# A change to a kernel

A Trainium2 kernel in raw Bass. Each change is traced through the code before it is run; then its result is given, and at the end why.

## The inputs

The reference program's inputs, by name, type and shape:

~~~text
x: float32 [1, 2048, 256]
ctx_1024: float32 [1, 1601, 256]
_lenS2: int32 [1]
L0_xattn_ln_g: float32 [256]
L0_xattn_ln_b: float32 [256]
L0_xattn_Wq: float32 [256, 1024]
L0_xattn_bq: float32 [1024]
L0_xattn_Wk: float32 [256, 1024]
L0_xattn_bk: float32 [1024]
L0_xattn_Wv: float32 [256, 1024]
L0_xattn_bv: float32 [1024]
L0_xattn_Wo: float32 [1024, 256]
L0_xattn_bo: float32 [256]
L0_ffn_gate_w: float32 [8, 256]
L0_ffn_w1: float32 [8, 512, 256]
L0_ffn_w2: float32 [8, 256, 512]
L0_ffn_w3: float32 [8, 512, 256]
~~~

## The kernel

This version passes the check below. Parts that the changes do not touch are left out, as marked.

~~~python
from contextlib import ExitStack
import concourse.bass as bass
from concourse import mybir
P = 128
F32 = mybir.dt.float32
BF16 = mybir.dt.bfloat16
I32 = mybir.dt.int32
U32 = mybir.dt.uint32
ALU = mybir.AluOpType
ACT = mybir.ActivationFunctionType
AX_X = mybir.AxisListType.X
S, D, H, HD = 2048, 256, 16, 64
L = 1601
E, FF = 8, 512
EPS = 1e-5
DT = D // P
KT = -(-L // P)
LP = KT * P
ST = S // P
PAIRS = H // 2
QC = 512
CH = S // QC
QT = QC // P
VW = 2 * HD + 1
BLOCKS = 2 * CH
LAG = 2
PRING = 4
QK_UNITS = 8
FT = FF // P
WC = 2 * DT * FF + FT * D
# ... lines 31 to 36 stand in the diff
class Plan:
    def __init__(self, kt):
        self.kt = kt
        self.gsize = [2] * (kt // 2) + [1] * (kt % 2)
        self.groups = len(self.gsize)
# ... lines 42 to 45 left out
        self.units = QK_UNITS + self.v_units
# ... lines 47 to 63 left out
    def parts_of(self, s):
        i, m = divmod(s, self.groups)
        ahead, at = (2, m - self.groups + 2) if m >= self.groups - 2 else (1, m + 2)
# ... lines 67 to 96 left out
def need(eng, sem, index, per, count, least=0):
    if isinstance(index, int):
        if per * index + count > 0:
            eng.wait_ge(sem, per * index + count)
    else:
        assert per * least + count > 0
# ... lines 103 to 108 stand in the diff
    with ExitStack() as whole:
        def sem(name):
            return whole.enter_context(nc.semaphore(name))
        def maker(stack):
            def sb(name, shape, dt=F32):
                return stack.enter_context(nc.sbuf_tensor(name, shape, dt))
# ... lines 115 to 117 left out
        sb, _ = maker(whole)
# ... lines 119 to 121 left out
        ident_b = sb("ident_b", [P, P], BF16)
        eps_col = sb("eps_col", [P, 1])
# ... lines 124 to 146 stand in the diff
        experts(nc, sem, maker, locals())
def prepare(nc, sem, maker, have):
    x, ctx_in, length, g, b = (have[k] for k in ("x", "ctx_in", "length", "g", "b"))
    rope, keypos, consts, cst = (have[k] for k in ("rope", "keypos", "consts", "cst"))
    zeros = have["zeros"]
    wo, bo, w_pairs, b_pairs, bv_cols, wo32, bob = (have[k] for k in (
        "wo", "bo", "w_pairs", "b_pairs", "bv_cols", "wo32", "bob"))
    w32, w_hi, w_lo, bqk, w_loaded, w_hi_made, w_lo_made = (have[k] for k in (
        "w32", "w_hi", "w_lo", "bqk", "w_loaded", "w_hi_made", "w_lo_made"))
    XH, XL, CHI, CLO, ropeq, ropek, invalid, validc, ident_b, eps_col, ident = (have[k] for k in (
        "XH", "XL", "CHI", "CLO", "ropeq", "ropek", "invalid", "validc", "ident_b", "eps_col", "ident"))
    NT = KT + ST
    with ExitStack() as ctx:
        sb, pb = maker(ctx)
# ... lines 161 to 169 left out
        GN = 4
        groups = [(r, t, min(t + GN, z)) for r, (a, z) in enumerate(rounds) for t in range(a, z, GN)]
        NG = len(groups)
        C_GROUPS = sum(r == 0 for r, _, _ in groups)
        stats = sb("stats", [P, NG, GN, 6])
        mv = sb("mv", [P, NG, GN, 2])
        std = sb("std", [P, NG, GN])
        rstd = sb("rstd", [P, NG, GN])
# ... lines 178 to 191 left out
        wo_loaded, bias_ready = sem("wo_loaded"), sem("bias_ready")
# ... lines 193 to 211 left out
        with nc.Block() as block:
# ... lines 213 to 348 left out
            def _(pool):
# ... lines 350 to 355 left out
                pool.tensor_tensor(w_lo[:], w32[:], w_hi[:], ALU.subtract).then_inc(w_lo_made, 1)
            @block.tensor
            def _(pe):
# ... lines 359 to 370 left out
                J = H * HD // P
# ... lines 372 to 374 left out
                ins.then_inc(bias_ready, 1)
def attend(nc, sem, maker, have):
    XH, XL, CHI, CLO, ropeq, ropek, invalid, validc, ident_b = (have[k] for k in (
        "XH", "XL", "CHI", "CLO", "ropeq", "ropek", "invalid", "validc", "ident_b"))
    w_pairs, b_pairs, o_dram = (have[k] for k in ("w_pairs", "b_pairs", "o_dram"))
    w32, w_hi, w_lo, bqk, w_loaded, w_hi_made, w_lo_made = (have[k] for k in (
        "w32", "w_hi", "w_lo", "bqk", "w_loaded", "w_hi_made", "w_lo_made"))
# ... lines 382 to 387 stand in the diff
        Q2 = [sb(f"Q2_{a}", [HD + 1, S], BF16) for a in range(2)]
# ... lines 389 to 396 stand in the diff
        by_cos = sb("by_cos", [P, 2, QC])
# ... lines 398 to 412 left out
        pj_ready = sem("pj_ready")
        pj_read_act = sem("pj_read_act")
        swapped = [sem(f"swapped{i}") for i in range(4)]
        cos_done, sin_done, sum_made, turn_done = sem("cos_done"), sem("sin_done"), sem("sum_made"), sem("turn_done")
        key0_made = sem("key0_made")
        qk_hi_made, qk_lo_made = sem("qk_hi_made"), sem("qk_lo_made")
        v_hi_made, v_lo_made = sem("v_hi_made"), sem("v_lo_made")
        q_loaded = [sem("q_loaded0"), sem("q_loaded1")]
        k_loaded = [sem("k_loaded0"), sem("k_loaded1")]
# ... lines 422 to 441 left out
        with nc.Block() as block:
            @block.tensor
            def _(pe):
                def program(pl):
                    def project(pair, u, least=0):
# ... lines 447 to 454 left out
                        if u < QK_UNITS:
                            kind, cols, n = pl.unit_block(u)
                            hi, lo = ((XH, XL), (CHI, CLO))[kind]
                            steps = [(w, z, d) for d in range(DT) for w, z in ((w_hi, hi), (w_hi, lo), (w_lo, hi))]
# ... lines 459 to 741 left out
            def _(pool):
                def program(pl):
# ... lines 744 to 779 left out
                    def slot(p, s, last):
# ... lines 781 to 802 left out
                    pool.tensor_copy(wo_hi[:], wo32[:]).then_inc(wo_hi_made, 1)
                    pool.wait_ge(wo_hi_made, 1)
                    pool.tensor_tensor(wo_lo[:], wo32[:], wo_hi[:], ALU.subtract)
                    for s in range(LAG):
                        slot(0, s, False)
                    body(pair, pool)
                for_key_count(pool, length, program)
# ... lines 810 to 815 stand in the diff
                        for h in range(2):
# ... lines 817 to 819 left out
                    def load_q(pair, a):
                        need(sp, qk_lo_made, pair, QK_UNITS, 4, 0 if isinstance(pair, int) else 1)
                        r = slice(a * HD, (a + 1) * HD)
                        sp.dma_start(Q1[a][0:HD, :], next_hi[0][r, :]).then_inc(q_loaded[a], 16)
                        sp.dma_start(Q1[a][HD:P, :], next_hi[0][r, :]).then_inc(q_loaded[a], 16)
                        sp.dma_start(Q2[a][0:HD, :], next_lo[0][r, :]).then_inc(q_loaded[a], 16)
                    def load_k(pair, a):
# ... lines 827 to 829 left out
                        sp.dma_start(K1[a][0:HD, 0:n], next_hi[1][r, 0:n]).then_inc(k_loaded[a], 16)
                        sp.dma_start(K1[a][HD:P, 0:n], next_lo[1][r, 0:n]).then_inc(k_loaded[a], 16)
                        sp.dma_start(K2[a][0:HD, 0:n], next_hi[1][r, 0:n]).then_inc(k_loaded[a], 16)
# ... lines 833 to 835 left out
                    def clear(p, k):
                        n = p * PAIR_CLEARS + k
                        if k < PAIR_CLEARS and n < CLEARS:
                            sp.dma_start(x_slots[n * P:(n + 1) * P, :], zeros[:]).then_inc(zeroed, 16)
                    def store(p, i):
                        a, c = set_of(i)
                        need(sp, o_made, p, BLOCKS, i + 1 + 2)
                        rows = o_dram[c * QC:(c + 1) * QC, :].rearrange("(t p) d -> p t d", p=P)
                        sp.dma_start(rows[:, :, bass.ds(p * P + a * HD, HD)], o_out[:, i % 2, :, :]).then_inc(o_stored[i % 2], 16)
                    def pair(p, last):
# ... lines 846 to 851 stand in the diff
                                if s == pl.hook_slot(u):
# ... lines 853 to 877 left out
                    for i in range(2):
                        sp.wait_ge(o_stored[i], 16 + 16 * PAIRS * BLOCKS // 2)
                for_key_count(sp, length, program)
def experts(nc, sem, maker, have):
    x, gate, w_exp, o_dram, out, wo_hi, wo_lo, bob = (have[k] for k in (
# ... lines 883 to 894 stand in the diff
        top = sb("top", [P, 4, QT])
        ew = sb("ew", [P, 4, QT])
        chosen = sb("chosen", [P, ST, E], BF16)
        before_b = sb("before_b", [P, P], BF16)
        ones_b = sb("ones_b", [P, P], BF16)
# ... lines 900 to 906 left out
        slot = sb("slot", [P, 2, ST], U32)
        first_low = sb("first_low", [P, 2, QT])
        ew_part = sb("ew_part", [P, 4, QT])
        high_weight = sb("high_weight", [P, ST])
# ... lines 911 to 916 left out
        row_f = sb("row_f", [1, 3, MT])
        tile_row = sb("tile_row", [1, MT], I32)
        x1_stored = sem("x1_stored")
        high_weighted, high_weights_set = sem("high_weighted"), sem("high_weights_set")
        scattered_low, scattered_high = sem("scattered_low"), sem("scattered_high")
        owner_made = sem("owner_made")
        project_out(nc, sem, maker, locals())
        mixture(nc, sem, maker, locals())
def project_out(nc, sem, maker, have):
    x, gate, o_dram, ident, eps_col, x1, yrows, logits, cst, out, x1_stored = (have[k] for k in (
        "x", "gate", "o_dram", "ident", "eps_col", "x1", "yrows", "logits", "cst", "out", "x1_stored"))
    rank8, x_slots, zeroed = (have[k] for k in ("rank8", "x_slots", "zeroed"))
    g8, pick, top, ew, chosen, before_b, ones_b, region, count, filled, tiles, tri = (have[k] for k in (
        "g8", "pick", "top", "ew", "chosen", "before_b", "ones_b", "region", "count", "filled", "tiles", "tri"))
    slot_of, slot_f, slot, first_low, ew_part, high_weight, ended, skipped, owner_f, owner = (have[k] for k in (
        "slot_of", "slot_f", "slot", "first_low", "ew_part", "high_weight", "ended", "skipped", "owner_f", "owner"))
    scatter_f, scatters, row_f, tile_row = (have[k] for k in ("scatter_f", "scatters", "row_f", "tile_row"))
    high_weighted, high_weights_set, scattered_low, scattered_high, owner_made = (have[k] for k in (
        "high_weighted", "high_weights_set", "scattered_low", "scattered_high", "owner_made"))
    at = P + KT + E
    rows_before = cst[:, at:at + P]
    experts_before = cst[:, at + P:at + P + E * E]
    multiples = cst[:, at + P + E * E:at + P + E * E + ST]
# ... lines 940 to 952 stand in the diff
        stats = sb("stats2", [P, 2, 6])
# ... lines 954 to 994 stand in the diff
                                 x1[:, c * QT:(c + 1) * QT, :]).then_inc(x1_stored, 16)
            @block.scalar
            def _(act):
                def load_x(c):
                    act.dma_start(x1[:, c * QT:(c + 1) * QT, :],
# ... lines 1000 to 1012 stand in the diff
                        act.wait_ge(ot_ready, t + 1)
                        if t >= 2:
                            act.wait_ge(wp_ready, t - 1)
                        act.activation(OH[:, t % 2, :, :], ot[t % 2][:].rearrange("p b k c -> p (b k) c"), ACT.Copy).then_inc(oh_made, 1)
                    t = step - 2
                    if 0 <= t < ST:
                        act.wait_ge(mv_made, t + 1)
                        act.activation(std[:, t % 2:t % 2 + 1], mv[:, t % 2, 1:2], ACT.Sqrt, bias=eps_col[:]).then_inc(sd_made, 1)
                    t = step - 4
                    if 0 <= t < ST:
                        act.wait_ge(yt_ready, t + 1)
# ... lines 1024 to 1042 stand in the diff
                def scatter_low(c):
                    if c == 0:
# ... lines 1045 to 1051 stand in the diff
                def scatter_high(c):
                    pool.wait_ge(scattered_low, 16 * QT * (c + 1))
                    pool.wait_ge(high_weighted, c + 1)
                    pool.tensor_copy(row_weights[:, batch(c)], high_weight[:, batch(c)]).then_inc(high_weights_set, 1)
                    pool.wait_ge(high_weights_set, c + 1)
# ... lines 1057 to 1076 stand in the diff
                def then(ins):
                    chain[0] += 1
                    ins.then_inc(picked, 1)
                    dve.wait_ge(picked, chain[0])
                def choose(c):
                    ranks = rank8.unsqueeze(1).to_broadcast([P, QT, E])
                    left = logits[:, batch(c), :]
                    dve.wait_ge(gp_read, QT * (c + 1))
# ... lines 1085 to 1096 left out
                    dve.tensor_tensor(chosen[:, batch(c), :], pick[0][:], pick[1][:], ALU.add).then_inc(chosen_made, 1)
                    dve.tensor_tensor(top[:, 2, :], top[:, 1, :], top[:, 0, :], ALU.subtract).then_inc(routed, 1)
                def place(c):
                    dve.wait_ge(pc_ready, c + 1)
                    dve.tensor_tensor(slot_of[:], pc[:, c * QT * E:(c + 1) * QT * E].rearrange("p (t e) -> p t e", e=E),
                                      region[:].unsqueeze(1).to_broadcast([P, QT, E]), ALU.add).then_inc(pc_read, 1)
                    dve.wait_ge(pc_read, c + 1)
                    for k in range(2):
                        then(dve.tensor_tensor(g8[k][:], slot_of[:], pick[k][:], ALU.mult))
                        then(dve.tensor_reduce(slot_f[:, k, :], g8[k][:], AX_X, ALU.add))
                    then(dve.tensor_tensor(slot_f[:, 2, :], slot_f[:, 0, :], slot_f[:, 1, :], ALU.min))
                    then(dve.tensor_tensor(slot_f[:, 3, :], slot_f[:, 0, :], slot_f[:, 1, :], ALU.max))
                    dve.tensor_copy(slot[:, :, batch(c)], slot_f[:, 2:4, :]).then_inc(slots_made, 1)
                def weights(c):
                    dve.wait_ge(exp_made, c + 1)
                    then(dve.tensor_scalar(ew[:, 1, :], ew[:, 0, :], 1.0, None, ALU.add))
                    then(dve.reciprocal(ew[:, 2, :], ew[:, 1, :]))
                    then(dve.tensor_tensor(ew[:, 3, :], ew[:, 0, :], ew[:, 2, :], ALU.mult))
                    then(dve.tensor_tensor(first_low[:, 0, :], slot_f[:, 0, :], slot_f[:, 1, :], ALU.is_lt))
                    then(dve.tensor_tensor(first_low[:, 1, :], slot_f[:, 0, :], slot_f[:, 1, :], ALU.is_gt))
                    for k, (into, done) in enumerate(((row_weights[:, batch(c)], low_weighted), (high_weight[:, batch(c)], high_weighted))):
                        for m in range(2):
                            then(dve.tensor_tensor(ew_part[:, 2 * k + m, :], ew[:, 2 + m, :], first_low[:, (k + m) % 2, :], ALU.mult))
                        dve.tensor_tensor(into, ew_part[:, 2 * k, :], ew_part[:, 2 * k + 1, :], ALU.add).then_inc(done, 1)
                    dve.wait_ge(high_weighted, c + 1)
                def owners():
# ... lines 1123 to 1142 left out
                    then(dve.tensor_scalar(row_f[:, 2, :], row_f[:, 1, :], float(E * S), None, ALU.min))
                    then(dve.tensor_copy(tile_row[:], row_f[:, 2, :]))
                    then(dve.tensor_scalar(scatter_f[:, 0, :], tile_numbers[0:1, :], tiles[0:1, 2, 0:1], None, ALU.is_ge))
                    then(dve.tensor_scalar(scatter_f[:, 1, :], scatter_f[:, 0, :], 1.0, None, ALU.add))
# ... lines 1147 to 1162 stand in the diff
                        dve.bn_stats(stats[:, t % 2, :], x1[:, t, :]).then_inc(st_made, 1)
                        dve.wait_ge(st_made, t + 1)
                        dve.bn_aggr(mv[:, t % 2, :], stats[:, t % 2, :]).then_inc(mv_made, 1)
                    t = step
                    if t < ST:
                        dve.wait_ge(oh_made, t + 1)
                        dve.tensor_tensor(OL[:, t % 2, :, :], ot[t % 2][:].rearrange("p b k c -> p (b k) c"), OH[:, t % 2, :, :],
                                          ALU.subtract).then_inc(ol_made, 1)
                    t = step - 3
                    if 0 <= t < ST:
# ... lines 1173 to 1187 stand in the diff
                        dve.tensor_copy(logits[:, t, :], gp[:, 0:E]).then_inc(gp_read, 1)
                    if step >= 2 * QT and step % QT == 0:
                        choose(step // QT - 2)
# ... lines 1191 to 1200 stand in the diff
                        pe.matmul(mine, ones_b[:], chosen[:, t:t + 1, :].to_broadcast([P, QT, E]), start=False, stop=False)
                    for t in range(c * QT, (c + 1) * QT - 1):
                        ins = pe.matmul(mine[:, (t + 1 - c * QT) * E:QT * E], ones_b[:],
                                        chosen[:, t:t + 1, :].to_broadcast([P, (c + 1) * QT - 1 - t, E]),
                                        start=False, stop=t == (c + 1) * QT - 2)
                    ins.then_inc(pc_ready, 1)
# ... lines 1207 to 1217 stand in the diff
                        pe.wait_ge(ol_made, t + 1)
# ... lines 1219 to 1236 stand in the diff
                        pe.wait_ge(yf_made, t + 1)
                        if t == 0:
# ... lines 1239 to 1245 stand in the diff
                        ins.then_inc(gp_ready, 1)
                places(CH - 1)
                pe.wait_ge(x1_made, ST - 1)
                for t in range(ST):
# ... lines 1250 to 1256 stand in the diff
        "high_weighted", "high_weights_set", "scattered_low", "scattered_high", "owner_made"))
    W3, W2 = DT * FF, 2 * DT * FF
    TURN = 6
# ... lines 1260 to 1265 stand in the diff
        hid_lo = sb("hid_lo", [P, 2, FF], BF16)
        hT = sb("hT", [P, 2, 2, FT, P], BF16)
        y_out = sb("y_out", [P, TURN, D])
        p1 = pb("p1", [P, FF])
        p3 = pb("p3", [P, FF])
        pxt = pb("pxt", [P, 2, DT, P], BF16)
        pht = [pb(f"pht{i}", [P, 2, FT, P], BF16) for i in range(2)]
        py = [pb(f"py{i}", [P, 512]) for i in range(2)]
# ... lines 1274 to 1280 stand in the diff
        hid_lo_made = sem("hid_lo_made")
# ... lines 1282 to 1286 left out
        row_weights = yrows[:, :, D + 1]
        def body(program, engine):
            program(0, range(1, MT), True)
        with nc.Block() as block:
            @block.sync
            def _(sp):
                def load(i, q=0):
# ... lines 1294 to 1298 left out
                    sp.wait_ge(rows_placed, sp.value_load(scatters[0:1, bass.ds(q * TURN + i, 1)], min_val=1, max_val=2))
                    sp.dma_start(x_in[:, i % TURN, :], x_slots[bass.ds(row, P), :]).then_inc(x_tile[i % TURN], 16)
                def turn(q, tiles_, last):
                    for j in tiles_:
                        if not last or j + TURN < tiles_.stop:
                            load(j + TURN, q)
                sp.sem_inc(rows_placed, 1)
                sp.wait_ge(owner_made, 1)
                sp.wait_ge(scattered_low, 16 * ST)
                for i in range(TURN + 1):
                    load(i)
                body(turn, sp)
            @block.scalar
            def _(act):
# ... lines 1313 to 1316 left out
                def results(i, q=0):
                    need(act, ht_ready, q, TURN, i + 1)
                    need(act, down_ready, q, TURN, i + 1)
                    act.activation(hT[:, i % 2, 0, :, :], pht[0][:, 0, :, :], ACT.Copy).then_inc(ht_hi_made, 1)
                    need(act, down_ready, q, TURN, i + 1 + 2)
                    need(act, y_stored[i % TURN], q, 16, 16 * (i // TURN))
                    act.activation(y_out[:, i % TURN, :], py[i % 2][:, 0:D], ACT.Identity,
                                   scale=x_in[:, i % TURN, D + 1:D + 2]).then_inc(y_made, 1)
# ... lines 1325 to 1334 left out
            def _(pool):
                def store(i):
                    pool.wait_ge(x_tile[i % TURN], 16 * (i // TURN + 1))
                    pool.wait_ge(y_made, i + 1 + 2)
                    if i >= 1:
                        pool.wait_ge(y_stored[(i - 1) % TURN], 16 * ((i - 1) // TURN + 1))
# ... lines 1341 to 1354 stand in the diff
                for i in range(MT):
                    store(i)
# ... lines 1357 to 1362 stand in the diff
                def hidden(i, q=0):
                    need(dve, silu_made, q, TURN, i + 1)
                    need(dve, up3_ready, q, TURN, i + 1)
                    dve.tensor_tensor(hid[:, i % 2, :], act_s[:, i % 2, :], p3[:], ALU.mult).then_inc(hid_made, 1)
                def low(i, q=0):
                    need(dve, hid_made, q, TURN, i + 1 + 1)
                    dve.tensor_tensor(hid_lo[:, i % 2, :], hid[:, i % 2, :], hi_half(hid[:, i % 2, :])[:, 1::2],
                                      ALU.subtract).then_inc(hid_lo_made, 1)
# ... lines 1371 to 1374 left out
                def turn(q, tiles_, last):
                    for j in tiles_:
                        turn_low(j - 1, q)
                        hidden(j, q)
# ... lines 1379 to 1400 stand in the diff
                    if which == 0:
# ... lines 1402 to 1404 left out
                    steps = [(h, w, d) for d in range(DT) for h, w in ((0, we_hi), (0, we_lo), (1, we_hi))]
                    for n, (h, w, d) in enumerate(steps):
                        at = which * W3 + d * FF
# ... lines 1408 to 1420 left out
                def down(expert, i, q=0):
# ... lines 1422 to 1424 left out
                    for f in range(FT):
                        for n, (h, w) in enumerate(((0, we_hi), (0, we_lo), (1, we_hi))):
                            at = W2 + f * D
# ... lines 1428 to 1431 left out
                def turn(q, tiles_, last):
# ... lines 1433 to 1435 left out
                    for j in tiles_:
# ... lines 1437 to 1442 left out
                        if j + 1 < tiles_.stop:
                            before, mine = mine, owner_of(j + 1)
                pe.sem_inc(down_ready, 2)
# ... lines 1446 to 1451 stand in the diff
                body(turn, pe)
# ... lines 1453 to 1497 left out
~~~

## The check

Each version is built for the chip and then run in the instruction-level simulator with its race detector on. The run must end, and the outputs must be finite and agree with the reference within bounds. A version can fail by a data race, a semaphore race, a deadlock, NaN or inf, wrong values, a read of memory that it has not written, or a refusal by the build. The simulator fills memory that was never written with NaN and refuses most reads of bytes that still belong to an earlier tile.

## Change 1, to the kernel above

~~~diff
--- before.py
+++ after.py
@@ -31,6 +31,8 @@
 MT = (2 * S + E * (P - 1)) // P
 KEY_TILES = (10, 11, 12, 13)
 RW = D + 2
+HALF = WC // 2
+POOL_HALVES, EARLY_HALVES = 12, 14
 SLOT_ROWS = E * S + P
 CLEARS = SLOT_ROWS // P
 PAIR_CLEARS = -(-CLEARS // (PAIRS - 1))
@@ -103,6 +105,24 @@
         eng.wait_ge(sem, index * per + count)
 def hi_half(ap):
     return ap.bitcast(BF16)
+def expert_space(we):
+    words, views, at = we[:].rearrange("p e c -> p (e c)"), {}, 0
+    for name, d, n, dt in (("XH", DT, S, BF16), ("XL", DT, S, BF16), ("CHI", DT, LP, BF16), ("CLO", DT, LP, BF16),
+                           ("ropeq", 2, S, F32), ("ropek", 2, LP, F32), ("invalid", 1, LP, BF16),
+                           ("next_q_hi", 1, S, BF16), ("next_k_hi", 1, LP, BF16),
+                           ("next_q_lo", 1, S, BF16), ("next_k_lo", 1, LP, BF16),
+                           ("w32", 3 * DT, P, F32), ("w_hi", 3 * DT, P, BF16), ("w_lo", 3 * DT, P, BF16),
+                           ("wo32", H * HD // P, D, F32)):
+        size = d * n if dt == F32 else d * n // 2
+        ap = words[:, at:at + size]
+        if dt == BF16:
+            ap = ap.bitcast(BF16)
+        views[name] = ap.rearrange("p (d n) -> p d n", d=d) if d > 1 else ap
+        at += size
+    assert at <= E * WC
+    return views
+def half(w, n):
+    return w[:, n // 2, (n % 2) * HALF:(n % 2 + 1) * HALF]
 def build(nc, x, ctx_in, length, g, b, w_pairs, b_pairs, bv_cols, wo, bo, gate, w_exp, rope, keypos, consts, out):
     o_dram = nc.dram_tensor("attention_out", [S, H * HD], F32, kind="Internal").ap()
     x_slots = nc.dram_tensor("expert_inputs", [SLOT_ROWS, RW], F32, kind="Internal").ap()
@@ -124,23 +144,20 @@
         wo_hi = sb("wo_hi", [P, H * HD // P, D], BF16)
         wo_lo = sb("wo_lo", [P, H * HD // P, D], BF16)
         bob = sb("bob", [P, D])
+        we = sb("we", [P, E, WC])
+        we_pairs = we[:].rearrange("p e c -> p (e c)").bitcast(BF16).rearrange("p (e c h) -> p e c h", e=E, h=2)
+        we_lo, we_hi = we_pairs[:, :, :, 0], we_pairs[:, :, :, 1]
+        we_loaded = [sem(f"we_loaded{e}") for e in range(E)]
+        early = expert_space(we)
         ident = cst[:, 0:P]
         rank8 = cst[:, P + KT:P + KT + 8]
         with ExitStack() as upto_attend:
             sb, _ = maker(upto_attend)
-            XH = sb("XH", [P, DT, S], BF16)
-            XL = sb("XL", [P, DT, S], BF16)
-            CHI = sb("CHI", [P, DT, LP], BF16)
-            CLO = sb("CLO", [P, DT, LP], BF16)
-            ropeq = sb("ropeq", [P, 2, S])
-            ropek = sb("ropek", [P, 2, LP])
-            invalid = sb("invalid", [P, LP], BF16)
+            XH, XL, CHI, CLO, ropeq, ropek, invalid = (early[k] for k in ("XH", "XL", "CHI", "CLO", "ropeq", "ropek", "invalid"))
             validc = sb("validc", [P, KT])
-            w32 = sb("w32", [P, 3, DT, P])
-            w_hi = sb("w_hi", [P, 3, DT, P], BF16)
-            w_lo = sb("w_lo", [P, 3, DT, P], BF16)
+            w32, w_hi, w_lo = (early[k].rearrange("p (k d) n -> p k d n", d=DT) for k in ("w32", "w_hi", "w_lo"))
             bqk = sb("bqk", [P, 2])
-            wo32 = sb("wo32", [P, H * HD // P, D])
+            wo32 = early["wo32"]
             w_loaded, w_hi_made, w_lo_made = sem("w_loaded"), sem("w_hi_made"), sem("w_lo_made")
             prepare(nc, sem, maker, locals())
             attend(nc, sem, maker, locals())
@@ -382,6 +399,7 @@
     length = have["length"].unsqueeze(0)
     wo32, wo_hi, wo_lo = (have[k] for k in ("wo32", "wo_hi", "wo_lo"))
     x_slots, zeros, zeroed = (have[k] for k in ("x_slots", "zeros", "zeroed"))
+    w_exp, we, we_loaded, early = (have[k] for k in ("w_exp", "we", "we_loaded", "early"))
     with ExitStack() as ctx:
         sb, pb = maker(ctx)
         Q1 = [sb(f"Q1_{a}", [P, S], BF16) for a in range(2)]
@@ -389,8 +407,8 @@
         K1 = [sb(f"K1_{a}", [P, LP], BF16) for a in range(2)]
         K2 = [sb(f"K2_{a}", [HD + 1, LP], BF16) for a in range(2)]
         VV = [sb(f"VV_{a}", [P, KT, VW], BF16) for a in range(2)]
-        next_hi = [sb("next_q_hi", [P, S], BF16), sb("next_k_hi", [P, LP], BF16)]
-        next_lo = [sb("next_q_lo", [P, S], BF16), sb("next_k_lo", [P, LP], BF16)]
+        next_hi = [early["next_q_hi"], early["next_k_hi"]]
+        next_lo = [early["next_q_lo"], early["next_k_lo"]]
         next_v = sb("next_v", [P, 2, KT, VW], BF16)
         q32 = sb("q32", [P, 4, QC])
         q32s = sb("q32s", [P, 4, QC])
@@ -810,6 +828,15 @@
             @block.sync
             def _(sp):
                 def program(pl):
+                    def load_expert(e):
+                        if e == 0:
+                            sp.wait_ge(pj_ready, PAIRS * pl.units)
+                            sp.wait_ge(turn_done, PAIRS * QK_UNITS)
+                            sp.wait_ge(qk_lo_made, PAIRS * QK_UNITS)
+                            for a in range(2):
+                                sp.wait_ge(q_loaded[a], 48 * PAIRS)
+                                sp.wait_ge(k_loaded[a], 48 * PAIRS)
+                        sp.dma_start(we[:, e, :], w_exp[e]).then_inc(we_loaded[e], 16)
                     def swap(pair, u, least=0):
                         kind, cols, n = pl.unit_block(u)
                         need(sp, pj_read_act, pair, QK_UNITS, u + 1, least)
@@ -846,6 +873,10 @@
                         for s in range(LAG, BLOCKS * pl.groups + LAG):
                             if s % pl.groups == 1 and s > pl.groups:
                                 store(p, s // pl.groups - 1)
+                            if last and s % pl.groups == 2 and 1 <= s // pl.groups < BLOCKS:
+                                load_expert(s // pl.groups - 1)
+                                if s // pl.groups == BLOCKS - 1:
+                                    load_expert(E - 1)
                             if last:
                                 continue
                             for u in range(QK_UNITS):
@@ -883,12 +914,11 @@
         "x", "gate", "w_exp", "o_dram", "out", "wo_hi", "wo_lo", "bob"))
     ident, ident_b, eps_col, rank8, cst, x_slots, zeroed = (have[k] for k in (
         "ident", "ident_b", "eps_col", "rank8", "cst", "x_slots", "zeroed"))
+    we, we_hi, we_lo, we_loaded = (have[k] for k in ("we", "we_hi", "we_lo", "we_loaded"))
     with ExitStack() as both:
         sb, _ = maker(both)
         x1 = sb("x1", [P, ST, D])
         yrows = sb("yrows", [P, ST, RW])
-        we_hi = sb("we_hi", [P, E, WC], BF16)
-        we_lo = sb("we_lo", [P, E, WC], BF16)
         logits = sb("logits", [P, ST, E])
         g8 = [sb(f"g8_{i}", [P, QT, E]) for i in range(3)]
         pick = [sb(f"pick{i}", [P, QT, E]) for i in range(2)]
@@ -940,13 +970,13 @@
     tile_numbers = cst[:, at + P + E * E + ST:at + P + E * E + ST + MT]
     first_row, partition = multiples, cst[:, P:P + 1]
     row_weights = yrows[:, :, D + 1]
-    w_exp, we_hi, we_lo = (have[k] for k in ("w_exp", "we_hi", "we_lo"))
-    HALF = WC // 2
+    we, we_hi, we_lo, we_loaded = (have[k] for k in ("we", "we_hi", "we_lo", "we_loaded"))
     wo_hi, wo_lo, bob = (have[k] for k in ("wo_hi", "wo_lo", "bob"))
     J = H * HD // P
     with ExitStack() as ctx:
         sb, pb = maker(ctx)
-        o_in = sb("o_in", [P, 2, J * P])
+        OB = 4
+        o_in = sb("o_in", [P, OB, J * P])
         OH = sb("OH", [P, 2, J, P], BF16)
         OL = sb("OL", [P, 2, J, P], BF16)
         gate_sb = sb("gate_sb", [P, DT, E])
@@ -954,41 +984,34 @@
         mv = sb("mv2", [P, 2, 2])
         std = sb("std2", [P, 2])
         rstd = sb("rstd2", [P, 2])
-        normed = sb("normed2", [P, 2, D])
-        WS = 3
-        we32 = sb("we32", [P, WS, HALF])
+        bias_rows = sb("bias_rows", [P, D], BF16)
         YF = sb("YF", [P, 2, DT, P])
         ot = [pb(f"ot{i}", [P, 2, 4, P]) for i in range(2)]
         wp = [pb(f"wp{i}", [P, 512]) for i in range(2)]
         yt = pb("yt", [P, 4, P])
         gp = pb("gp", [P, 512])
-        o_loaded = [sem("o_loaded0"), sem("o_loaded1")]
+        o_loaded = [sem(f"o_loaded{i}") for i in range(OB)]
         x_in_loaded = [sem(f"x_in_loaded{c}") for c in range(CH)]
         gate_loaded = sem("gate_loaded")
-        bias_added = sem("bias_added")
+        bias_high, bias_ready = sem("bias_high"), sem("out_bias_ready")
         ot_ready, oh_made, ol_made = sem("ot_ready"), sem("oh_made"), sem("ol_made")
         wp_ready, x1_made, st_made, mv_made, sd_made, rs_made, nm_made = (sem(n) for n in (
             "wp_ready", "x1_made", "st_made", "mv_made", "sd_made", "rs_made", "nm_made"))
-        yt_ready, yf_made, y_hi_made, y_lo_made, gp_ready, gp_read = (sem(n) for n in (
-            "yt_ready", "yf_made", "y_hi_made", "y_lo_made", "gp_ready", "gp_read"))
-        we_loaded = [sem(f"we_loaded{i}") for i in range(WS)]
-        we_hi_made, we_lo_made = sem("we_hi_made"), sem("we_lo_made")
+        yt_ready, yf_made, gp_ready, gp_read = (sem(n) for n in ("yt_ready", "yf_made", "gp_ready", "gp_read"))
         routed, picked, exp_made, chosen_made, pc_ready, pc_read, counted, slots_made, low_weighted = (sem(n) for n in (
             "routed", "picked", "exp_made", "chosen_made", "pc_ready", "pc_read", "counted", "slots_made", "low_weighted"))
         pc = gp[:, E:E + ST * E]
         counts = wp[0][:, 0:E]
         def batch(c):
             return slice(c * QT, (c + 1) * QT)
-        def half(w, n):
-            return w[:, n // 2, (n % 2) * HALF:(n % 2 + 1) * HALF]
         STEPS = ST + 5
         with nc.Block() as block:
             @block.sync
             def _(sp):
                 for t in range(ST):
-                    if t >= 2:
-                        sp.wait_ge(ot_ready, t - 1)
-                    sp.dma_start(o_in[:, t % 2, :], o_dram[t * P:(t + 1) * P, :]).then_inc(o_loaded[t % 2], 16)
+                    if t >= OB:
+                        sp.wait_ge(ot_ready, t - OB + 1)
+                    sp.dma_start(o_in[:, t % OB, :], o_dram[t * P:(t + 1) * P, :]).then_inc(o_loaded[t % OB], 16)
                 for c in range(CH):
                     sp.wait_ge(x1_made, QT * (c + 1))
                     sp.dma_start(out[0, c * QC:(c + 1) * QC, :].rearrange("(t p) d -> p t d", p=P),
@@ -1000,13 +1023,9 @@
                                   x[0, c * QC:(c + 1) * QC, :].rearrange("(t p) d -> p t d", p=P)).then_inc(x_in_loaded[c], 16)
                 load_x(0)
                 act.dma_start(gate_sb[:], gate).then_inc(gate_loaded, 16)
-                def load_half(n):
-                    act.dma_start(we32[:, n % WS, :], w_exp[n // 2, :, (n % 2) * HALF:(n % 2 + 1) * HALF]).then_inc(we_loaded[n % WS], 16)
                 def exponential(c):
                     act.wait_ge(routed, c + 1)
                     act.activation(ew[:, 0, :], top[:, 2, :], ACT.Exp).then_inc(exp_made, 1)
-                load_half(0)
-                load_half(1)
                 for step in range(STEPS):
                     t = step
                     if t < ST:
@@ -1024,19 +1043,10 @@
                         if t >= 2:
                             act.wait_ge(gp_ready, t - 1)
                         act.activation(YF[:, t % 2, :, :], yt[:, 0:DT, :], ACT.Copy).then_inc(yf_made, 1)
-                        act.activation(yrows[:, t, 0:D].bitcast(BF16)[:, 0:D], normed[:, t % 2, :], ACT.Copy).then_inc(y_hi_made, 1)
-                    n = step
-                    if n < 2 * E:
-                        act.wait_ge(we_loaded[n % WS], 16 * (n // WS + 1))
-                        act.activation(half(we_hi, n), we32[:, n % WS, :], ACT.Copy).then_inc(we_hi_made, 1)
-                        if n + 2 < 2 * E:
-                            if n + 2 >= WS:
-                                act.wait_ge(we_lo_made, n + 3 - WS)
-                            load_half(n + 2)
                     if step % QT == 0 and step // QT + 1 < CH:
                         load_x(step // QT + 1)
-                    if step >= 2 * QT + 1 and (step - 1) % QT == 0:
-                        exponential((step - 1) // QT - 2)
+                    if step >= 2 * QT + 2 and (step - 2) % QT == 0:
+                        exponential((step - 2) // QT - 2)
                 exponential(CH - 1)
             @block.gpsimd
             def _(pool):
@@ -1045,7 +1055,6 @@
                         pool.wait_ge(zeroed, 16 * CLEARS)
                     pool.wait_ge(slots_made, c + 1)
                     pool.wait_ge(low_weighted, c + 1)
-                    pool.wait_ge(y_lo_made, QT * (c + 1))
                     for t in range(c * QT, (c + 1) * QT):
                         pool.indirect_dma_start(x_slots, bass.IndirectOffsetOnAxis(slot[:, 0, t:t + 1], 0),
                                                 yrows[:, t, :], None).then_inc(scattered_low, 16)
@@ -1057,20 +1066,16 @@
                     for t in range(c * QT, (c + 1) * QT):
                         pool.indirect_dma_start(x_slots, bass.IndirectOffsetOnAxis(slot[:, 1, t:t + 1], 0),
                                                 yrows[:, t, :], None).then_inc(scattered_high, 16)
-                for step in range(STEPS):
-                    n = step
-                    if n < 2 * E:
-                        pool.wait_ge(we_hi_made, n + 1)
-                        pool.tensor_tensor(half(we_lo, n), we32[:, n % WS, :], half(we_hi, n), ALU.subtract).then_inc(we_lo_made, 1)
-                    t = step - 4
-                    if 0 <= t < ST:
-                        pool.wait_ge(y_hi_made, t + 1)
-                        pool.tensor_tensor(yrows[:, t, 0:D].bitcast(BF16)[:, D:2 * D], normed[:, t % 2, :], yrows[:, t, 0:D].bitcast(BF16)[:, 0:D], ALU.subtract).then_inc(y_lo_made, 1)
-                    if step >= 2 * QT + 2 and step % QT == 2:
-                        scatter_low(step // QT - 2)
-                    if step >= 3 * QT and step % QT == 0:
-                        scatter_high(step // QT - 3)
-                scatter_low(CH - 1)
+                for n in range(POOL_HALVES):
+                    if n % 2 == 0:
+                        pool.wait_ge(we_loaded[n // 2], 16)
+                    pool.tensor_tensor(half(we_lo, n), half(we, n), half(we_hi, n), ALU.subtract)
+                scatter_low(0)
+                scatter_low(1)
+                scatter_high(0)
+                scatter_low(2)
+                scatter_high(1)
+                scatter_low(3)
             @block.vector
             def _(dve):
                 chain = [0]
@@ -1147,16 +1152,18 @@
                     dve.tensor_copy(scatters[:], scatter_f[:, 1, :]).then_inc(owner_made, 1)
                 ids = yrows[:].bitcast(I32)
                 dve.tensor_scalar(ids[:, :, D], first_row, partition, None, ALU.add)
+                dve.memset(ones_b[:], 1.0)
+                dve.tensor_scalar(bias_rows[:], bob[:], 2.0 / P, None, ALU.mult).then_inc(bias_high, 1)
+                dve.wait_ge(bias_high, 1)
+                dve.scalar_tensor_tensor(out=bias_rows[P // 2:P, :], in0=bob[P // 2:P, :], scalar=2.0 / P, in1=bias_rows[P // 2:P, :],
+                                         op0=ALU.mult, op1=ALU.subtract).then_inc(bias_ready, 1)
                 dve.tensor_copy(before_b[:], rows_before)
-                dve.memset(ones_b[:], 1.0)
                 dve.tensor_scalar(region[:], rank8, -float(S), float(E * S), ALU.mult, ALU.add)
                 for step in range(STEPS):
                     t = step - 2
                     if 0 <= t < ST:
                         if t % QT == 0:
                             dve.wait_ge(x_in_loaded[t // QT], 16)
-                        dve.tensor_tensor(x1[:, t, :], x1[:, t, :], bob[:], ALU.add).then_inc(bias_added, 1)
-                        dve.wait_ge(bias_added, t + 1)
                         dve.wait_ge(wp_ready, t + 1)
                         dve.tensor_tensor(x1[:, t, :], wp[t % 2][:, 0:D], x1[:, t, :], ALU.add).then_inc(x1_made, 1)
                         dve.wait_ge(x1_made, t + 1)
@@ -1173,15 +1180,12 @@
                         dve.wait_ge(sd_made, t + 1)
                         dve.reciprocal(rstd[:, t % 2:t % 2 + 1], std[:, t % 2:t % 2 + 1]).then_inc(rs_made, 1)
                         dve.wait_ge(rs_made, t + 1)
-                        if t >= 2:
-                            dve.wait_ge(yt_ready, t - 1)
-                            dve.wait_ge(y_lo_made, t - 1)
-                        dve.tensor_scalar(normed[:, t % 2, :], x1[:, t, :], mv[:, t % 2, 0:1], rstd[:, t % 2:t % 2 + 1],
+                        dve.tensor_scalar(yrows[:, t, 0:D], x1[:, t, :], mv[:, t % 2, 0:1], rstd[:, t % 2:t % 2 + 1],
                                           ALU.subtract, ALU.mult).then_inc(nm_made, 1)
-                    if step >= 2 * QT + 1 and (step - 1) % QT == 0:
-                        place((step - 1) // QT - 2)
                     if step >= 2 * QT + 2 and (step - 2) % QT == 0:
-                        weights((step - 2) // QT - 2)
+                        place((step - 2) // QT - 2)
+                    if step >= 2 * QT + 3 and (step - 3) % QT == 0:
+                        weights((step - 3) // QT - 2)
                     t = step - 5
                     if 0 <= t < ST:
                         dve.wait_ge(gp_ready, t + 1)
@@ -1191,10 +1195,14 @@
                 place(CH - 1)
                 weights(CH - 1)
                 owners()
+                for n in range(POOL_HALVES, EARLY_HALVES):
+                    dve.wait_ge(we_loaded[n // 2], 16)
+                    dve.tensor_tensor(half(we_lo, n), half(we, n), half(we_hi, n), ALU.subtract)
             @block.tensor
             def _(pe):
                 def places(c):
                     pe.wait_ge(chosen_made, c + 1)
+                    pe.wait_ge(gp_read, min(QT * (c + 1) + 1, ST))
                     mine = pc[:, c * QT * E:(c + 1) * QT * E]
                     pe.matmul(mine, before_b[:], chosen[:, batch(c), :].rearrange("p t e -> p (t e)"), start=True, stop=False)
                     for t in range(c * QT):
@@ -1207,11 +1215,11 @@
                 for step in range(STEPS):
                     t = step
                     if t < ST:
-                        pe.wait_ge(o_loaded[t % 2], 16 * (t // 2 + 1))
+                        pe.wait_ge(o_loaded[t % OB], 16 * (t // OB + 1))
                         if t >= 2:
                             pe.wait_ge(ol_made, t - 1)
                         for j in range(J):
-                            ins = pe.transpose(ot[t % 2][:, j // 4, j % 4, :], o_in[:, t % 2, j * P:(j + 1) * P], ident)
+                            ins = pe.transpose(ot[t % 2][:, j // 4, j % 4, :], o_in[:, t % OB, j * P:(j + 1) * P], ident)
                         ins.then_inc(ot_ready, 1)
                     t = step - 1
                     if 0 <= t < ST:
@@ -1219,18 +1227,21 @@
                         if t >= 2:
                             pe.wait_ge(x1_made, t - 1)
                         steps = [(z, w, j) for j in range(J) for z, w in ((OH, wo_hi), (OH, wo_lo), (OL, wo_hi))]
+                        if t == 0:
+                            pe.wait_ge(bias_ready, 1)
+                        pe.matmul(wp[t % 2][:, 0:D], ones_b[:], bias_rows[:], start=True, stop=False)
                         for n, (z, w, j) in enumerate(steps):
-                            ins = pe.matmul(wp[t % 2][:, 0:D], z[:, t % 2, j, :], w[:, j, :], start=n == 0, stop=n == len(steps) - 1)
+                            ins = pe.matmul(wp[t % 2][:, 0:D], z[:, t % 2, j, :], w[:, j, :], start=False, stop=n == len(steps) - 1)
                         ins.then_inc(wp_ready, 1)
-                    if step >= 2 * QT + 1 and (step - 1) % QT == 0:
-                        places((step - 1) // QT - 2)
+                    if step >= 2 * QT + 2 and (step - 2) % QT == 0:
+                        places((step - 2) // QT - 2)
                     t = step - 4
                     if 0 <= t < ST:
                         pe.wait_ge(nm_made, t + 1)
                         if t >= 1:
                             pe.wait_ge(yf_made, t)
                         for d in range(DT):
-                            ins = pe.transpose(yt[:, d, :], normed[:, t % 2, d * P:(d + 1) * P], ident)
+                            ins = pe.transpose(yt[:, d, :], yrows[:, t, d * P:(d + 1) * P], ident)
                         ins.then_inc(yt_ready, 1)
                     t = step - 5
                     if 0 <= t < ST:
@@ -1239,7 +1250,7 @@
                             pe.wait_ge(gate_loaded, 16)
                         else:
                             pe.wait_ge(gp_read, t)
-                        if t >= QT and t % QT == 0:
+                        if t >= QT and t % QT == 1:
                             pe.wait_ge(pc_read, t // QT)
                         for d in range(DT):
                             ins = pe.matmul(gp[:, 0:E], YF[:, t % 2, d, :], gate_sb[:, d, :], start=d == 0, stop=d == DT - 1)
@@ -1250,7 +1261,7 @@
                     ins = pe.matmul(counts, ones_b[:], chosen[:, t, :], start=t == 0, stop=t == ST - 1)
                 ins.then_inc(counted, 1)
 def mixture(nc, sem, maker, have):
-    out, yrows, we_hi, we_lo = (have[k] for k in ("out", "yrows", "we_hi", "we_lo"))
+    out, yrows, we, we_hi, we_lo, we_loaded = (have[k] for k in ("out", "yrows", "we", "we_hi", "we_lo", "we_loaded"))
     ident_b, x_slots, x1_stored = (have[k] for k in ("ident_b", "x_slots", "x1_stored"))
     slot, high_weight, owner, scatters, tile_row = (have[k] for k in ("slot", "high_weight", "owner", "scatters", "tile_row"))
     high_weighted, high_weights_set, scattered_low, scattered_high, owner_made = (have[k] for k in (
@@ -1260,6 +1271,7 @@
     with ExitStack() as ctx:
         sb, pb = maker(ctx)
         x_in = sb("x_in", [P, TURN, RW])
+        x_lo = sb("x_lo", [P, 2, D], BF16)
         xT = sb("xT", [P, 2, 2, DT, P], BF16)
         act_s = sb("act_s", [P, 2, FF])
         hid = sb("hid", [P, 2, FF])
@@ -1274,7 +1286,8 @@
         rows_placed = sem("rows_placed")
         load_turn = sem("load_turn")
         x_tile = [sem(f"x_tile{i}") for i in range(TURN)]
-        xt_ready, xt_made = sem("xt_ready"), sem("xt_made")
+        late_lo_made = sem("late_lo_made")
+        x_lo_made, xt_ready, xt_made = sem("x_lo_made"), sem("xt_ready"), sem("xt_made")
         up1_ready, up3_ready = sem("up1_ready"), sem("up3_ready")
         silu_made = sem("silu_made")
         hid_made = sem("hid_made")
@@ -1341,14 +1354,15 @@
                     ids = x_in[:, i % TURN, :].bitcast(I32)[:, D:D + 1]
                     pool.indirect_dma_start(out[0], bass.IndirectOffsetOnAxis(ids, 0), y_out[:, i % TURN, :], None,
                                             bounds_check=S - 1, oob_is_err=False, compute_op=ALU.add).then_inc(y_stored[i % TURN], 16)
-                last = slice((CH - 1) * QT, ST)
-                pool.wait_ge(scattered_low, 16 * ST)
-                pool.wait_ge(high_weighted, CH)
-                pool.tensor_copy(row_weights[:, last], high_weight[:, last]).then_inc(high_weights_set, 1)
-                pool.wait_ge(high_weights_set, CH)
-                for t in range((CH - 1) * QT, ST):
-                    pool.indirect_dma_start(x_slots, bass.IndirectOffsetOnAxis(slot[:, 1, t:t + 1], 0),
-                                            yrows[:, t, :], None).then_inc(scattered_high, 16)
+                for c in range(CH - 2, CH):
+                    pool.wait_ge(scattered_low, 16 * QT * (c + 1))
+                    pool.wait_ge(high_weighted, c + 1)
+                    some = slice(c * QT, (c + 1) * QT)
+                    pool.tensor_copy(row_weights[:, some], high_weight[:, some]).then_inc(high_weights_set, 1)
+                    pool.wait_ge(high_weights_set, c + 1)
+                    for t in range(c * QT, (c + 1) * QT):
+                        pool.indirect_dma_start(x_slots, bass.IndirectOffsetOnAxis(slot[:, 1, t:t + 1], 0),
+                                                yrows[:, t, :], None).then_inc(scattered_high, 16)
                 pool.wait_ge(scattered_high, 16 * ST)
                 pool.sem_inc(rows_placed, 1)
                 pool.wait_ge(x1_stored, 16 * CH)
@@ -1357,6 +1371,12 @@
                 pool.wait_ge(y_stored[(MT - 1) % TURN], 16 * ((MT - 1) // TURN + 1))
             @block.vector
             def _(dve):
+                def split_x(i):
+                    dve.wait_ge(x_tile[i % TURN], 16 * (i // TURN + 1))
+                    if i >= 2:
+                        dve.wait_ge(xt_ready, i - 1)
+                    dve.tensor_tensor(x_lo[:, i % 2, :], x_in[:, i % TURN, 0:D], hi_half(x_in[:, i % TURN, 0:D])[:, 1::2],
+                                      ALU.subtract).then_inc(x_lo_made, 1)
                 def turn_x(i, q=0):
                     need(dve, xt_ready, q, TURN, i + 1)
                     dve.tensor_copy(xT[:, i % 2, :, :, :], pxt[:]).then_inc(xt_made, 1)
@@ -1379,22 +1399,31 @@
                         if not last or j + 1 < tiles_.stop:
                             turn_x(j + 1, q)
                         low(j, q)
+                        if j + 2 < tiles_.stop:
+                            split_x(j + 2)
                 dve.sem_inc(hid_made, 1)
                 dve.sem_inc(ht_lo_made, 1)
+                for n in range(EARLY_HALVES, 2 * E):
+                    dve.wait_ge(we_loaded[n // 2], 16)
+                    dve.tensor_tensor(half(we_lo, n), half(we, n), half(we_hi, n), ALU.subtract).then_inc(late_lo_made, 1)
+                split_x(0)
+                split_x(1)
                 turn_x(0)
                 hidden(0)
                 turn_x(1)
                 low(0)
+                split_x(2)
                 body(turn, dve)
                 turn_low(MT - 1)
             @block.tensor
             def _(pe):
                 def turn_x(i, q=0):
-                    need(pe, x_tile[i % TURN], q, 16, 16 * (i // TURN + 1))
+                    need(pe, x_lo_made, q, TURN, i + 1)
                     need(pe, xt_made, q, TURN, i)
-                    for h in range(2):
-                        for d in range(DT):
-                            ins = pe.transpose(pxt[:, h, d, :], x_in[:, i % TURN, :].bitcast(BF16)[:, (h * DT + d) * P:(h * DT + d + 1) * P], ident_b[:])
+                    for d in range(DT):
+                        pe.transpose(pxt[:, 0, d, :], hi_half(x_in[:, i % TURN, 0:D])[:, 2 * d * P + 1:2 * (d + 1) * P:2], ident_b[:])
+                    for d in range(DT):
+                        ins = pe.transpose(pxt[:, 1, d, :], x_lo[:, i % 2, d * P:(d + 1) * P], ident_b[:])
                     ins.then_inc(xt_ready, 1)
                 def up(expert, which, i, q=0):
                     need(pe, xt_made, q, TURN, i + 1)
@@ -1446,6 +1475,7 @@
                 pe.wait_ge(owner_made, 1)
                 first = pe.value_load(owner[0:1, 0:1], min_val=0, max_val=E - 1)
                 turn_x(0)
+                pe.wait_ge(late_lo_made, 2 * E - EARLY_HALVES)
                 up(first, 0, 0)
                 up(first, 1, 0)
                 turn_x(1)
~~~

### Trace

1. Hunks in order.
- Constants `HALF`, `POOL_HALVES=12`, `EARLY_HALVES=14`.
- `expert_space` and `half`: views over the words of `we`.
- `build`: `we` [P,8,3072] fp32, interleaved `we_hi`/`we_lo`, eight `we_loaded`; XH, ropes, w32 and wo32 become views.
- `attend`: `next_hi`/`next_lo` become views; SP gains `load_expert`.
- `experts`: the two split weight buffers go.
- `project_out`: `o_in` has 4 slots; `normed`, `we32` and the y hi/lo semaphores go; bias rows enter PSUM `wp`.
- ACT: weight and y splitting go; exp moves one step.
- Pool: the step loop becomes 12 subtractions and a fixed scatter order.
- DVE: bias rows, `yrows` written directly, place/weights later, halves 12 and 13.
- PE: `places` and the `pc_read` wait move; bias matmul added.
- `mixture`: `x_lo`, `x_lo_made`, `late_lo_made`, `split_x`; two high chunks are scattered here instead of one.

2. Do the early views fit? Words: XH and XL 4096, CHI and CLO 3328 (7424), ropeq 4096 (11520), ropek 3328 (14848), invalid 832 (15680), the four next views 3712 (19392), w32 768, w_hi and w_lo 768 (20928), wo32 2048: 22976, against 8*3072 = 24576. The assertion holds.

3. Are all experts loaded, and after the old readers? For 7 groups, `s % 7 == 2` with `s // 7` from 1 to 7 gives s = 9, 16, ..., 51: experts 0 to 6, and 7 with the last. Before expert 0, SP waits `pj_ready` (PE reads of X, C, w), `turn_done`, `qk_lo_made`, and 48*8 on each q/k load, matching three DMAs of 16 per pair. The last reads of `invalid` and the `turn_done` increments are in lines left out. Pool's `wo_lo` subtraction reads wo32 at its program's start, before all its slots. Nothing printed contradicts the waits.

4. Does the in-place split work? `half(we_lo, n)` writes the low half of each word while the same element's word and high half are read. Every element stays in its own word, and high plus residual restores the weight closely. Each half waits for its expert's 16, except odd halves on Pool, which follow the even one. Halves 0-11 are Pool's, 12-13 DVE's, 14-15 DVE's in `mixture` with PE waiting `late_lo_made` for 2. Covered.

5. Bias: rows 0-63 hold h = bf16(2b/128), rows 64-127 hold 2b/128-h. The ones matmul gives 64h + 64(2b/128-h) = b. Both SBUF inputs start at partition 64, so the quadrants agree. The `ones_b` memset precedes `bias_ready`. The bias matmul has `start=True`, and later ones accumulate. Correct.

6. Shared bank `gp`/`pc`: can `places` collide with a logits read? At PE step 10 `places(0)` waits `gp_read` 5; logits matmuls t=0..4 were issued by step 9, so all are read. Then t=5 at step 10 satisfies `t % QT == 1` and waits `pc_read` 1, given by DVE `place(0)` at its step 10. The middle trip: `places(1)` at 14 waits 9, t=9 waits `pc_read` 2. The last `places(3)` waits 16. No cycle: DVE reads t=4 at step 9, before it needs `pc_ready`.

7. Is exp in order? ACT takes exp(0) at step 10 after `choose(0)` at DVE step 8; `weights(0)` at 11 precedes `choose(1)` at 12, so `pick`, `top` and `ew` are not overwritten early. The last, exp(3), follows the loop. Closed.

8. `o_in`: t=4 waits `ot_ready` 1, t=15 waits 12; each frees its slot. `yrows` t is complete before `low_weighted`, since logits for the chunk depend on `nm_made`, so dropping `y_lo_made` is harmless.

9. `split_x`: i=2 waits `xt_ready` 1; in turn j=20, i=22 waits 21, already given by tile 20. The last is i=38, since MT=39. PE's slices 1:256:2 and 257:512:2 hold 128 columns each. No cycle appears.

10. Pool scatters: what do the waits on `scattered_low` mean now? In the old loop, `step % QT == 2` gave low0 at 10, low1 at 14, low2 at 18, and high0 at 12, high1 at 16, high2 at 20. So high0 waited for 64 when only four scatters, 64 increments in all, had been issued. The value was a full total each time.

11. The new order is `scatter_low(0)`, `scatter_low(1)`, `scatter_high(0)`. At `pool.wait_ge(scattered_low, 16 * QT * (c + 1))` with c=0 the threshold is 64, but eight DMAs adding up to 128 are issued. Can chunk 1's increments help reach 64 while a chunk 0 scatter is unfinished? Both use one semaphore. The Trainium skill's DMA page says that two in-flight DMAs sharing a semaphore can let a wait pass before the earlier one landed, and that only the full total is proof; the same issuing queue gives no completion order.

12. Does another line close it? `high_weighted` 1 comes from DVE and says nothing of the DMAs. `scatter_low(1)` waits `zeroed` only for c=0, plus `slots_made` and `low_weighted`, none tied to chunk 0's landing. After the wait, `pool.tensor_copy(row_weights[:, batch(c)], ...)` overwrites column D+1 of the `yrows` that chunk 0's DMAs read. An early pass would thus also be a write against an in-flight read.

13. The pattern recurs: high1 waits 128 with low2 issued (192). Of the four chunks' waits, only c=3's is for the full 256.

14. Ranking: the printed synchronization elsewhere (`o_loaded`, `x_tile`, `y_stored`) separates in-flight slots by semaphore, and here that separation is missing. The first affected point is high0's wait for 64 of a possible 128, present on the program's fixed order. The buffer overwrite is its consequence. The forecast is a semaphore race; a simulator that finishes one queue's DMAs in order would leave a pass possible.

Verdict before the run: it fails with a semaphore race (chance of passing: 12 in 100).

### Result

The version failed with a semaphore race.

~~~text
SemaphoreRace: Pool (I-87793) waits for semaphore $180 scattered_low >= 64, which can be met by Pool (I-87768) (incremented it to 16), Pool (I-87771) (incremented it to 32), Pool (I-87774) (incremented it to 48), Pool (I-87777) (incremented it to 64) and also by Pool (I-87782) (incremented it to 80), Pool (I-87785) (incremented it to 96), Pool (I-87788) (incremented it to 112), Pool (I-87791) (incremented it to 128): on hardware the wait may pass after either.
~~~

## Trying a fix

Step 11 found this fault: the wait for 64 is the one in `scatter_high(0)`. Increments to 16 through 64 belong to `scatter_low(0)`, those to 80 through 128 to `scatter_low(1)`, which has no order after the first four. Chunk 2 repeats it.

~~~diff
--- before.py
+++ after.py
@@ -1054,4 +1054,6 @@
                     if c == 0:
                         pool.wait_ge(zeroed, 16 * CLEARS)
+                    if c > 0:
+                        pool.wait_ge(scattered_low, 16 * QT * c)
                     pool.wait_ge(slots_made, c + 1)
                     pool.wait_ge(low_weighted, c + 1)
~~~

The new waits for 64, 128 and 192 each count every increment issued so far, so each chunk's low scatters follow the previous chunk's landing and the later waits become exact. No semaphore or space is added, and each wait rests only on DMAs already issued, so no cycle arises. The remaining risk is a second fault behind the first, likely in the early expert loads, whose last old readers are partly left out. Chance of passing: 77 in 100.

The patched version passed the check.

The pass confirms that the waits for 64, 128 and 192 before later low scatters satisfy the check; the patched version was not run on a chip. It cures the fault but orders more than needed: `scatter_high` needs its own chunk landed, while each low batch now waits for the one before, giving up their overlap. The `mixture` wait for 192 is covered too, by the wait before `scatter_low(3)`. No second fault appeared.

## Why change 1 failed

A later increment is safe if it is ordered after the wait, or after the increments the wait counted. The rule is the check's; the Trainium skill's DMA page agrees that DMAs in flight on one semaphore can let a wait pass early. Before the change, program order put later low scatters after the wait. On a chip, a low row could carry the high weight (not run).

The trace in hindsight. Steps 10 and 11 decided it, and both hold. Recounted: old low scatters at steps 10, 14, 18 and high at 12, 16, 20; 22976 of 24576 words; `MT` 39.

Step 13's further place follows from the printed order: 128 against 192. The message reports the first place alone, but the patch orders the low scatters behind both. Step 3 rested in part on left-out lines, the last reads of `invalid` and the `turn_done` increments. The pass of the patched version, which leaves those lines alone, gives the check no objection there. Step 14's doubt about a pass is settled: the checker objects.

To carry over. When a change reorders DMA batches that share one semaphore, add up all increments issued before each wait. A threshold below that total no longer proves that the earlier batch has landed, unless the increments beyond it are ordered after those it counts, or the waiting engine already knows that the counted ones have landed.
